# A change to a kernel

A Trainium2 kernel in raw Bass. Each change is traced through the code before it is run; then its result is given, and at the end why.

## The inputs

From the reference program:

~~~python
kernel_name = 'mk_dlrm_tower_d1_rec_r8_e086f3'
~~~

The reference program's inputs, by name, type and shape:

~~~text
dense_ctx: float32 [512, 16]
ids: int32 [512, 39]
tbl_0: float32 [125000, 16]
tbl_1: float32 [12500, 16]
tbl_2: float32 [12500, 16]
tbl_3: float32 [12500, 16]
tbl_4: float32 [1000, 16]
tbl_5: float32 [12500, 16]
tbl_6: float32 [1000, 16]
tbl_7: float32 [12500, 16]
tbl_8: float32 [125000, 16]
tbl_9: float32 [1250, 16]
tbl_10: float32 [1000, 16]
tbl_11: float32 [12500, 16]
tbl_12: float32 [1250, 16]
tbl_13: float32 [1250, 16]
tbl_14: float32 [1250, 16]
tbl_15: float32 [125000, 16]
tbl_16: float32 [1250, 16]
tbl_17: float32 [1250, 16]
tbl_18: float32 [1000, 16]
tbl_19: float32 [1250, 16]
tbl_20: float32 [1000, 16]
tbl_21: float32 [12500, 16]
tbl_22: float32 [12500, 16]
tbl_23: float32 [1250, 16]
tbl_24: float32 [1000, 16]
tbl_25: float32 [1250, 16]
tbl_26: float32 [12500, 16]
tbl_27: float32 [1000, 16]
tbl_28: float32 [1000, 16]
tbl_29: float32 [12500, 16]
tbl_30: float32 [12500, 16]
tbl_31: float32 [1250, 16]
tbl_32: float32 [12500, 16]
tbl_33: float32 [1000, 16]
tbl_34: float32 [12500, 16]
tbl_35: float32 [1000, 16]
tbl_36: float32 [12500, 16]
tbl_37: float32 [125000, 16]
tbl_38: float32 [1250, 16]
W_top1: float32 [400, 512]
b_top1: float32 [512]
W_top2: float32 [512, 256]
b_top2: float32 [256]
W_top3: float32 [256, 1]
L0_rec_f0: float32 [1521, 128]
L0_rec_f1: float32 [4992, 128]
L0_rec_f2: float32 [4992, 128]
~~~

## The kernel

This version passes the check below. Parts that the changes do not touch are left out, as marked.

~~~python
from contextlib import ExitStack
import numpy as np
import concourse.bass as bass
from concourse import mybir
BATCH, FIELDS, DIM, CROSS, CONTEXT = 512, 39, 16, 128, 16
HIDDEN1, HIDDEN2 = 512, 256
P = 128
GROUPS = P // FIELDS
GF = GROUPS * FIELDS
SPT = P // DIM
SPS = SPT * GROUPS
TILES = BATCH // SPT
STEPS = -(-TILES // GROUPS)
LAST_TILES = TILES - (STEPS - 1) * GROUPS
SHIFTS = (FIELDS + 1) // 2
PAIR_CHUNKS = -(-SHIFTS // GROUPS)
AGAIN = PAIR_CHUNKS * GROUPS - 1
FCOLS = FIELDS + 1
YF = 4
Y_CHUNKS = -(-FIELDS // YF)
Y_BANKS = 5
W1_PIECES = 6
W1_COLS = FIELDS * CROSS // W1_PIECES
FIRST_CHUNKS = 3
FIRST_GATHERS = -(-SPT // GROUPS)
FIRST_COLS = FIRST_GATHERS * GROUPS * DIM
FIRST_IDS = GROUPS * FIRST_GATHERS
WARM_UP = 23
SHIFTED = (FIELDS + PAIR_CHUNKS - 1) * GROUPS
S_BUFS = (PAIR_CHUNKS + 1) * GROUPS * P // BATCH
W2_FIELDS = 3
MLP_LOADS = 12
W2_WHOLE = 6
W2_EVERY = (FIELDS - W2_WHOLE) // W2_WHOLE
W2_LOADS = [W2_WHOLE // W2_FIELDS, 6, FIELDS // W2_FIELDS]
INIT_V, INIT_G, MULT_V, ADD_V, ADD_G = range(5)
KIND = [INIT_V, INIT_G, MULT_V, ADD_V, ADD_G, MULT_V, ADD_V, ADD_G, MULT_V, ADD_V]
SLOT = {c: i for i, c in enumerate(c for c in range(Y_CHUNKS) if KIND[c] in (ADD_V, ADD_G))}
def chunk_fields(c):
    return min(YF, FIELDS - c * YF)
PRODUCTS = sum(k != MULT_V for k in KIND)
PRODUCTS_TO = [sum(k != MULT_V for k in KIND[:c + 1]) for c in range(Y_CHUNKS)]
V_STEPS = [chunk_fields(c) if KIND[c] == MULT_V else 1 if KIND[c] == ADD_V else 0
           for c in range(Y_CHUNKS)]
V_OPS_TO = [sum(V_STEPS[:c + 1]) for c in range(Y_CHUNKS)]
V_OPS = V_OPS_TO[-1]
G_OPS_TO = [sum(k == ADD_G for k in KIND[:c + 1]) for c in range(Y_CHUNKS)]
G_OPS = G_OPS_TO[-1]
AT_ROWS = 2
AT_MULTIPLY = [2, 3, 5, 8, 11, 14, 17]
AT_SUM = [7, 10, 13, 16, 19, 22, 25]
AT_R0 = 29
AT_ROWS_FIRST = 16
AT_MULTIPLY_FIRST = [20, 21, 22, 23, 24, 25, 26]
AT_SUM_FIRST = [22, 23, 24, 25, 26, 27, 28]
AT_MULTIPLY_SECOND = [5, 6, 8, 10, 12, 14, 17]
AT_SUM_SECOND = [9, 11, 13, 15, 17, 20, 23]
FIRST_ADDS_AT = {5: 4, 8: 7}
TILE_ROWS_AT = {2: 1, 4: 2}
TILE_SPREAD_AT = {2: 1, 11: 2}
TILE_SPREAD_ON_AT = {3: 1, 12: 2}
TILE_PAIRS_AT = {3: 1, 13: 2}
TILE_PAIRS_ON_AT = {4: 1, 14: 2}
TILE_SUMS_AT = {6: 1, 15: 2}
TILE_SUMS_ON_AT = {7: 1, 17: 2}
def multiplies_at(s):
    if isinstance(s, int) and s < 2:
        return AT_MULTIPLY_SECOND if s else AT_MULTIPLY_FIRST
    return AT_MULTIPLY
def rows_at(s):
    return AT_ROWS_FIRST if isinstance(s, int) and s == 0 else AT_ROWS
def is_first(s):
    return isinstance(s, int) and s == 0
def sums_at(s):
    if isinstance(s, int) and s < 2:
        return AT_SUM_SECOND if s else AT_SUM_FIRST
    return AT_SUM
PAIR_BUFS = 3
GATHERS_BEGUN = 4
GATHERS_AT = [(4, 5), (6,), (7,), (0,), (1, 2), (3,)]
FIRST_GATHERS_AT = [
    [[(1, tuple(range(SPT)))], [], [(2, (0, 1, 2, 3))], [(2, (4, 5))], [(2, (6, 7))], []],
    [[(3, (0, 1))], [(3, (2, 3))], [(3, (4, 5))], [(3, (6, 7))], [(4, (0, 1))], [(4, (2, 3))]],
]
AT_FOLD, AT_X2 = 2, 3
AT_S = 8
R1_LATE = 2
def program(nc, ids, offsets, table, identity, spread, w0_upper, w0_lower, w1, w2, dense, wt1,
            wt1_context, bt1, wt2, bt2, wt3, out):
    f32, f32r, i32 = mybir.dt.float32, mybir.dt.float32r, mybir.dt.int32
    ALU, ACT, AX = mybir.AluOpType, mybir.ActivationFunctionType, mybir.AxisListType
    ctx = ExitStack()
    with ctx:
        def sb(name, shape, dtype):
            return ctx.enter_context(nc.sbuf_tensor(name, shape, dtype))
        def ps(name):
            return ctx.enter_context(nc.psum_tensor(name, [P, 512], f32))
        def sem(name):
            return ctx.enter_context(nc.semaphore(name))
# ... lines 100 to 102 left out
        identity_sb = sb("identity_sb", [GF, GF], f32)
        w0 = sb("w0", [GF, PAIR_CHUNKS * CROSS], f32)
        pairs = sb("pairs", [GF, PAIR_BUFS, GROUPS * P], f32)
        w1_hi = sb("w1_hi", [P, FIELDS * CROSS], f32r)
        with ExitStack() as until_layer_2:
            w1_lo = until_layer_2.enter_context(
                nc.sbuf_tensor("w1_lo", [P, FIELDS * CROSS], f32r))
        with ExitStack() as until_w2_rounded:
            w2_raw = until_w2_rounded.enter_context(
                nc.sbuf_tensor("w2_raw", [P, FIELDS * CROSS], f32))
        w2_lo = sb("w2_lo", [P, FIELDS * CROSS], f32r)
        w2_hi = w1_hi
        w2_whole = sb("w2_whole", [P, W2_WHOLE * CROSS], f32)
        wt1_sb = sb("wt1_sb", [P, 3, HIDDEN1], f32)
        wt1_context_raw = sb("wt1_context_raw", [3 * CONTEXT, HIDDEN1], f32)
        wt1_context_parts = sb("wt1_context_parts", [3 * CONTEXT, HIDDEN1], f32r)
        wt2_sb = sb("wt2_sb", [P, HIDDEN1 // P, HIDDEN2], f32)
        wt3_sb = sb("wt3_sb", [P, HIDDEN2 // P], f32)
        bt1_sb = sb("bt1_sb", [P, HIDDEN1 // P], f32)
        bt2_sb = sb("bt2_sb", [P, HIDDEN2 // P], f32)
# ... lines 123 to 125 left out
        gathered = sb("gathered", [GF, 2, P], f32)
        x0_rows = sb("x0_rows", [P, 2, GROUPS, FCOLS], f32)
        x0_diag = sb("x0_diag", [P, 2, GROUPS, SPT * FCOLS], f32)
        x1_hi = sb("x1_hi", [P, 2, GROUPS * P], f32r)
        x1_lo = sb("x1_lo", [P, 2, GROUPS * P], f32r)
        prod = sb("prod", [P, len(SLOT), YF * CROSS], f32)
        acc_v = sb("acc_v", [P, 2, YF * CROSS], f32)
        acc_g = sb("acc_g", [P, 2, YF * CROSS], f32)
        x2 = sb("x2", [P, 2, CROSS], f32)
        r0 = sb("r0", [P, BATCH], f32)
        r2 = sb("r2", [P, BATCH], f32)
        with ExitStack() as until_rounded:
            S = until_rounded.enter_context(nc.sbuf_tensor("S", [P, FCOLS, BATCH], f32))
        s_lo = sb("s_lo", [P, FCOLS, BATCH], f32r)
        S_flat = S[:, :, :].rearrange("p f b -> p (f b)")
# ... lines 141 to 150 left out
        with ExitStack() as early:
            def sb_early(name, shape, dtype):
                return early.enter_context(nc.sbuf_tensor(name, shape, dtype))
# ... lines 154 to 164 left out
        scratch = [nc.dram_tensor(f"x0_scratch{i}", [FIELDS + AGAIN, GROUPS * P], f32).ap()
# ... lines 166 to 171 left out
        rep_ready = sem("rep_ready")
        w1_loaded = [sem(f"w1_loaded{i}") for i in range(W1_PIECES)]
        mlp_loaded = sem("mlp_loaded")
        w2_loaded = [sem(f"w2_loaded{i}") for i in range(len(W2_LOADS) - 1)]
        rows_known = sem("rows_known")
        rows_taken = sem("rows_taken")
        gather_done = [sem("gather_done0"), sem("gather_done1")]
# ... lines 179 to 188 left out
        g_op = sem("g_op")
        ones_set = sem("ones_set")
        w0_ready = sem("w0_ready")
        w1_hi_ready = sem("w1_hi_ready")
        w1_lo_ready = sem("w1_lo_ready")
        transposed = sem("transposed")
        transposed_first = sem("transposed_first")
        rows_copied = sem("rows_copied")
        pairs_ready = sem("pairs_ready")
        pairs_used = sem("pairs_used")
# ... lines 199 to 203 left out
        v_op = sem("v_op")
        folded = sem("folded")
        x2_ready = sem("x2_ready")
        s_made = sem("s_made")
# ... lines 208 to 217 left out
        def loads_to(s):
            return s * 2 * 16 - 16
        def gathers_to(par, pair):
            return (pair + par) * SPT * 16
        def tile_parts(s):
            return s + GROUPS
        def writes_to(par, pair):
            return (pair + par) * 2 * 16
        def pair_rows(c):
            return GF
        def wait(engine, semaphore, value):
            if not isinstance(value, int) or value > 0:
                engine.wait_ge(semaphore, value)
        def y_bank(c):
            return y_ps[c % Y_BANKS]
        def rep_bank(t):
            return (y_ps[0] if t == 0 else s_ps)[0:GF, 0:P]
        def shifted_place(c):
            if c < FIRST_CHUNKS:
                return s_ps[0:GF, (c + 1) * P:(c + 2) * P]
            return rows_ps[0:GF, (c - FIRST_CHUNKS) * P:(c - FIRST_CHUNKS + 1) * P]
        def wait_chunk_used(engine, c, n):
            if KIND[c] == MULT_V:
                wait(engine, v_op, n * V_OPS + V_OPS_TO[c])
            else:
                wait(engine, prod_ready, n * PRODUCTS + PRODUCTS_TO[c])
        def tiles_of(s):
            return LAST_TILES if isinstance(s, int) and s == STEPS - 1 else GROUPS
        def has(s, ahead):
            return not isinstance(s, int) or s + ahead < STEPS
        def run_steps(engine, step, last_pairs=1):
            step(0, 0, 0)
            step(1, 1, 0)
            with engine.Fori(1, STEPS // 2 - last_pairs) as k:
                step(k * 2, 0, k)
                step(k * 2 + 1, 1, k)
            for s in range(STEPS - 2 * last_pairs, STEPS):
                step(s, s % 2, s // 2)
        block = ctx.enter_context(nc.Block())
        @block.sync
        def _(sp):
# ... lines 259 to 267 left out
                sp.dma_start(w1_raw[:, i * cols:(i + 1) * cols],
                             w1[:, i * cols:(i + 1) * cols]).then_inc(w1_loaded[i], 16)
            def load_later():
                for dst, src in ((wt1_sb[:, :, :], wt1), (wt2_sb[:, :, :], wt2),
                                 (wt3_sb[:, :], wt3), (bt1_sb[:, :], bt1), (bt2_sb[:, :], bt2),
                                 (w2_whole[:, :], w2[:, 0:W2_WHOLE * CROSS])):
                    sp.dma_start(dst, src).then_inc(mlp_loaded, 16)
                for i in range(3):
                    rows = slice(i * CONTEXT, (i + 1) * CONTEXT)
                    sp.dma_start(wt1_context_raw[rows, :], wt1_context).then_inc(mlp_loaded, 16)
                    sp.dma_start(dense_raw[rows, :], dense).then_inc(mlp_loaded, 16)
            def to_scratch_and_back(s, par, pair):
                sp.wait_ge(gather_done[par], gathers_to(par, pair))
# ... lines 281 to 304 left out
            def diag(s, par, pair):
                sp.wait_ge(rows_copied, tile_parts(s))
                sp.sem_inc(sp_waits_over, 1)
                wait(sp, s_made, (s - 1) * GROUPS)
                sp.sem_inc(sp_waits_over, 1)
                for b in range(SPT):
                    rows = slice(b * DIM, (b + 1) * DIM)
                    sp.dma_start(x0_diag[rows, par, :, b * FCOLS:(b + 1) * FCOLS],
                                 x0_rows[rows, par, :, :]).then_inc(diag_loaded[par], 16)
# ... lines 314 to 326 left out
            diag(STEPS - 1, 1, STEPS // 2 - 1)
            sp.wait_ge(y_for_scalar, TILES * PRODUCTS)
            sp.wait_ge(y_for_vector, TILES * (Y_CHUNKS - PRODUCTS))
            for i in range(len(W2_LOADS) - 1):
                cols = slice(W2_LOADS[i] * W2_FIELDS * CROSS, W2_LOADS[i + 1] * W2_FIELDS * CROSS)
                sp.dma_start(w2_raw[:, cols], w2[:, cols]).then_inc(w2_loaded[i], 16)
            sp.wait_ge(y_ready, 1)
            sp.dma_start(out, y_sb[:, :]).then_inc(out_written, 16)
            sp.wait_ge(out_written, 16)
        @block.gpsimd
        def _(gp):
            def take_rows(s, par, pair):
                wait(gp, gather_done[par], gathers_to(par, pair - 1))
                gp.sem_inc(waits_over, 1)
                nc.gpsimd.tensor_copy(
                    rows_now[:, par, :],
                    rows_sb[:, bass.ds(s * SPT + FIRST_IDS - SPT, SPT)]).then_inc(rows_taken, 1)
            def gather(s, par, pair, which):
                gp.wait_ge(rows_taken, s)
                wait(gp, transposed, s - 2)
                wait(gp, scratch_written[par], writes_to(par, pair - 1))
                gp.sem_inc(waits_over, 1)
                for r in which:
                    nc.gpsimd.indirect_dma_start(
                        out=gathered[:, par, r * DIM:(r + 1) * DIM], out_offset=None, in_=table,
                        in_offset=bass.IndirectOffsetOnAxis(ap=rows_now[:, par, r:r + 1], axis=0),
                    ).then_inc(gather_done[par], 16)
            def add(s, par, t, c):
                n, tp = s * GROUPS + t, (par * GROUPS + t) % 2
                width = chunk_fields(c) * CROSS
                gp.wait_ge(prod_ready, n * PRODUCTS + PRODUCTS_TO[c])
                wait(gp, g_op, n * G_OPS + G_OPS_TO[c] - 1)
                nc.gpsimd.tensor_tensor(acc_g[:, tp, 0:width], acc_g[:, tp, 0:width],
                                        prod[:, SLOT[c], 0:width], ALU.add).then_inc(g_op, 1)
            def step(s, par, pair):
                for t in range(tiles_of(s)):
                    for i, c in enumerate(c for c in range(Y_CHUNKS) if KIND[c] == ADD_G):
                        if i < 2:
                            at = t * 2 + i
                            if isinstance(s, int) and s < 2:
                                for of, which in FIRST_GATHERS_AT[s][at]:
                                    if which[0] == 0:
                                        take_rows(of, of % 2, of // 2)
                                    gather(of, of % 2, of // 2, which)
                            elif GATHERS_AT[at][0] >= GATHERS_BEGUN:
                                if has(s, 2):
                                    gather(s + 2, par, pair + 1, GATHERS_AT[at])
                            elif has(s, 3):
                                if GATHERS_AT[at][0] == 0:
                                    take_rows(s + 3, 1 - par, pair + 1 + par)
                                gather(s + 3, 1 - par, pair + 1 + par, GATHERS_AT[at])
                        if not is_first(s) or t > 0:
                            add(s, par, t, c)
            gp.wait_ge(ids_loaded, 32)
            nc.gpsimd.tensor_tensor(rows_sb[:, :], ids_sb[:, :],
                                    offsets_sb[:, :].to_broadcast(
                                        [GF, FIRST_IDS + (STEPS - 1) * SPT]),
                                    ALU.add).then_inc(rows_known, 1)
            gp.wait_ge(rows_known, 1)
            for r in range(FIRST_IDS):
                nc.gpsimd.indirect_dma_start(
# ... lines 388 to 390 left out
                if r == FIRST_GATHERS - 1:
                    gp.sem_inc(first_begun, 1)
            run_steps(gp, step, 2)
            for i in range(W2_LOADS[0], FIELDS // W2_FIELDS):
                cols = slice(i * W2_FIELDS * CROSS, (i + 1) * W2_FIELDS * CROSS)
                gp.wait_ge(w2_hi_ready, i - W2_LOADS[0] + 1)
                nc.gpsimd.tensor_tensor(
                    w2_lo[:, cols], w2_raw[:, cols],
                    w2_hi[:, cols], ALU.subtract).then_inc(w2_lo_ready, 1)
        @block.scalar
        def _(act):
            def copy_rows(s, par, pair):
                tiles = tiles_of(s)
                act.wait_ge(transposed, s)
                wait(act, v_op, (s - 1) * GROUPS * V_OPS)
                wait(act, diag_loaded[par], pair * SPT * 16)
                nc.scalar.activation(
                    x0_rows[:, par, 0:tiles, 0:FIELDS],
                    rows_ps[:, 0:GF].rearrange("p (f t) -> p t f", t=GROUPS)[:, 0:tiles, :],
                    ACT.Copy).then_inc(rows_copied, 1)
            def round_x1(s, par):
                width = tiles_of(s) * P
                act.wait_ge(pairs_used, s * PAIR_CHUNKS)
                nc.scalar.activation(x1_hi[:, par, 0:width], x1_ps[:, 0:width],
                                     ACT.Copy).then_inc(x1_hi_ready, 1)
            def copy_rep(t):
                act.wait_ge(x0_spread, t * 3 + (1 if t == 0 else 2))
                wait(act, first_pairs, t * 2)
                nc.scalar.activation(first_rep, rep_bank(t), ACT.Copy).then_inc(rep_ready, 1)
            def copy_tile_rows(t):
                act.wait_ge(transposed_first, t + 1)
                nc.scalar.activation(x0_rows[:, 0, t, 0:FIELDS],
                                     x1_ps[:, GROUPS * P:GROUPS * P + FIELDS],
                                     ACT.Copy).then_inc(rows_copied, 1)
            def round_tile(t):
                act.wait_ge(first_summed, t + 1)
                cols = slice(t * P, (t + 1) * P)
                nc.scalar.activation(x1_hi[:, 0, cols], x1_ps[:, cols],
                                     ACT.Copy).then_inc(x1_hi_ready, 1)
            def copy_s(s, t):
                n = s * GROUPS + t
                act.wait_ge(s_made, n + 1)
                nc.scalar.activation(
                    S[:, :, bass.ds(s * SPS + t * SPT, SPT)],
                    s_ps[:, 0:SPT * FCOLS].rearrange("p (b f) -> p f b", f=FCOLS),
                    ACT.Copy).then_inc(s_copied, 1)
# ... lines 437 to 455 left out
            def step(s, par, pair):
                if not is_first(s):
                    act.wait_ge(rows_copied, tile_parts(s))
                for t in range(tiles_of(s)):
                    if is_first(s):
                        act.wait_ge(rows_copied, t + 1)
                    for c in range(Y_CHUNKS):
                        at = t * Y_CHUNKS + c
                        if KIND[c] != MULT_V:
                            multiply(s, par, t, c)
                        if is_first(s):
                            if at in TILE_ROWS_AT:
                                copy_tile_rows(TILE_ROWS_AT[at])
                            if at in TILE_SPREAD_AT:
                                copy_rep(TILE_SPREAD_AT[at])
                            if at in TILE_SUMS_ON_AT:
                                round_tile(TILE_SUMS_ON_AT[at])
                        if has(s, 1):
                            if at == rows_at(s):
                                copy_rows(s + 1, 1 - par, pair + par)
                            if at == sums_at(s)[-1]:
                                round_x1(s + 1, 1 - par)
                        if c == AT_S:
                            if t > 0:
                                copy_s(s, t - 1)
                            elif not isinstance(s, int) or s > 0:
                                copy_s(s - 1, GROUPS - 1)
            nc.scalar.dma_start(offsets_sb[:, :], offsets).then_inc(ids_loaded, 16)
            def round_w1(i):
                cols = slice(i * W1_COLS, (i + 1) * W1_COLS)
                act.wait_ge(w1_loaded[i], 16)
                nc.scalar.activation(w1_hi[:, cols], w1_raw[:, cols],
                                     ACT.Copy).then_inc(w1_hi_ready, 1)
            round_w1(0)
            copy_rep(0)
            act.wait_ge(ones_set, 1)
            copy_tile_rows(0)
            round_w1(1)
            round_tile(0)
            for i in range(2, W1_PIECES):
                round_w1(i)
            run_steps(act, step)
            def round_w2(i):
                cols = slice(i * W2_FIELDS * CROSS, (i + 1) * W2_FIELDS * CROSS)
                if i in W2_LOADS:
                    act.wait_ge(w2_loaded[W2_LOADS.index(i)], 16)
                nc.scalar.activation(w2_hi[:, cols], w2_raw[:, cols],
                                     ACT.Copy).then_inc(w2_hi_ready, 1)
            act.wait_ge(mlp_loaded, MLP_LOADS * 16)
            nc.scalar.activation(wt1_context_parts[:, :], wt1_context_raw[:, :],
                                 ACT.Copy).then_inc(context_rounded, 1)
            nc.scalar.activation(dense_parts[:, :], dense_raw[:, :],
                                 ACT.Copy).then_inc(context_rounded, 1)
            copy_s(STEPS - 1, LAST_TILES - 1)
            act.wait_ge(pairs_used, (STEPS - 1) * PAIR_CHUNKS)
            act.wait_ge(s_copied, TILES)
            for f in range(W2_WHOLE, FIELDS):
                i = f - W2_WHOLE
# ... lines 514 to 529 left out
        def _(dve):
            def multiply_pairs(s, par, c):
                width, rows, buf = tiles_of(s) * P, pair_rows(c), c % PAIR_BUFS
                begin = c * GROUPS * P
                shifted = x0_shifted[0:rows, begin:begin + width]
                if isinstance(s, int) and s == 1 and c < FIRST_CHUNKS:
                    dve.wait_ge(x0_first_loaded, 2 * 16)
                else:
                    dve.wait_ge(x0_loaded, loads_to(s))
                if c >= PAIR_BUFS:
                    dve.wait_ge(pairs_used, (s - 1) * PAIR_CHUNKS + c - PAIR_BUFS + 1)
                elif isinstance(s, int) and s == 1:
                    dve.wait_ge(first_summed, GROUPS)
                else:
                    dve.wait_ge(pairs_used, (s - 2) * PAIR_CHUNKS + max(
                        i for i in range(PAIR_CHUNKS) if i % PAIR_BUFS == c) + 1)
                nc.vector.tensor_tensor(pairs[0:rows, buf, 0:width], x0_rep[0:rows, 0:width],
                                        shifted, ALU.mult).then_inc(pairs_ready, 1)
            def expand_tile(t):
                dve.wait_ge(first_done[t], FIRST_GATHERS * 16)
                shape = [GF, FIRST_GATHERS, GROUPS, DIM]
                into = by_tile[:, t * FIRST_COLS:(t + 1) * FIRST_COLS]
                rows = first_gathered[:, t * FIRST_GATHERS * DIM:(t + 1) * FIRST_GATHERS * DIM]
                nc.vector.tensor_tensor(
                    into.rearrange("p (g j d) -> p g j d", g=FIRST_GATHERS, j=GROUPS),
                    rows.rearrange("p (g d) -> p g d", d=DIM).unsqueeze(2).to_broadcast(shape),
                    group_mask.unsqueeze(1).unsqueeze(3).to_broadcast(shape),
                    ALU.mult).then_inc(by_tile_ready, 1)
            def multiply_tile(t, begin, end):
                dve.wait_ge(rep_ready, t + 1)
                dve.wait_ge(x0_spread, t * 3 + (2 if begin == 0 else 3))
                wait(dve, first_summed, t)
                bank = s_ps[0:GF, P:4 * P] if begin == 0 else rows_ps[0:GF, :]
                count = end - begin
                nc.vector.tensor_tensor(
                    pairs_flat[:, begin * P:end * P].rearrange("p (c w) -> p c w", w=P),
                    bank.rearrange("p (c w) -> p c w", w=P),
                    first_rep.unsqueeze(1).to_broadcast([GF, count, P]),
                    ALU.mult).then_inc(first_pairs, 1)
            def rest_of_tile(t):
                cols = slice(t * P, (t + 1) * P)
                dve.wait_ge(x1_hi_ready, t + 1)
                nc.vector.tensor_tensor(x1_lo[:, 0, cols], x1_ps[:, cols], x1_hi[:, 0, cols],
                                        ALU.subtract).then_inc(x1_lo_ready, 1)
            def sum_tile(t):
                nc.vector.tensor_reduce(
                    r0[:, t * SPT:(t + 1) * SPT],
                    x1_ps[:, t * P:(t + 1) * P].rearrange("p (b d) -> p b d", d=DIM),
                    axis=AX.X, op=ALU.add).then_inc(r0_ready, 1)
            def rest_of_x1(s, par):
                width = tiles_of(s) * P
                dve.wait_ge(x1_hi_ready, tile_parts(s))
                nc.vector.tensor_tensor(x1_lo[:, par, 0:width], x1_ps[:, 0:width],
                                        x1_hi[:, par, 0:width], ALU.subtract).then_inc(x1_lo_ready, 1)
            def sum_x1(s, par):
                tiles = tiles_of(s)
                nc.vector.tensor_reduce(
                    r0[:, bass.ds(s * SPS, tiles * SPT)],
                    x1_ps[:, 0:tiles * P].rearrange("p (b d) -> p b d", d=DIM),
                    axis=AX.X, op=ALU.add).then_inc(r0_ready, 1)
            def steps_on(lane, c):
                before = max((i for i in range(c) if V_STEPS[i]), default=None)
                if before is None:
                    return 0
                done = lane + 1 if KIND[before] == MULT_V else 1
                return V_OPS_TO[before] - V_STEPS[before] + done
            def accumulate(s, par, t, c):
                n, tp = s * GROUPS + t, (par * GROUPS + t) % 2
                if KIND[c] == MULT_V:
                    dve.wait_ge(y_for_vector, n * (Y_CHUNKS - PRODUCTS) + c + 1 - PRODUCTS_TO[c])
                    dve.wait_ge(prod_ready, n * PRODUCTS + PRODUCTS_TO[0])
                    for i in range(chunk_fields(c)):
# ... lines 602 to 604 left out
                        nc.vector.scalar_tensor_tensor(
                            lane, y_bank(c)[:, i * CROSS:(i + 1) * CROSS],
                            x0_rows[:, par, t, f:f + 1], lane, ALU.mult, ALU.add).then_inc(v_op, 1)
                else:
                    dve.wait_ge(prod_ready, n * PRODUCTS + PRODUCTS_TO[c])
                    lanes = slice(0, chunk_fields(c) * CROSS)
                    dve.wait_ge(v_op, n * V_OPS + steps_on(chunk_fields(c) - 1, c))
                    nc.vector.tensor_tensor(acc_v[:, tp, lanes], acc_v[:, tp, lanes],
                                            prod[:, SLOT[c], lanes], ALU.add).then_inc(v_op, 1)
            def add_product(c):
                width = chunk_fields(c) * CROSS
                dve.wait_ge(prod_ready, PRODUCTS_TO[c])
                wait(dve, g_op, G_OPS_TO[c] - 1)
                nc.vector.tensor_tensor(acc_g[:, 0, 0:width], acc_g[:, 0, 0:width],
                                        prod[:, SLOT[c], 0:width], ALU.add).then_inc(g_op, 1)
            def merge(n, tp):
                dve.wait_ge(v_op, (n + 1) * V_OPS)
                dve.wait_ge(g_op, (n + 1) * G_OPS)
                nc.vector.tensor_tensor(acc_v[:, tp, :], acc_v[:, tp, :], acc_g[:, tp, :],
                                        ALU.add).then_inc(folded, 1)
            def fold(n, tp):
                dve.wait_ge(folded, n * 2 + 1)
                nc.vector.tensor_tensor(acc_v[:, tp, 0:2 * CROSS], acc_v[:, tp, 0:2 * CROSS],
                                        acc_v[:, tp, 2 * CROSS:4 * CROSS], ALU.add).then_inc(folded, 1)
            def make_x2(n, tp):
                dve.wait_ge(folded, n * 2 + 2)
                wait(dve, s_made, n - 1)
                nc.vector.tensor_tensor(x2[:, tp, :], acc_v[:, tp, 0:CROSS],
                                        acc_v[:, tp, CROSS:2 * CROSS], ALU.add).then_inc(x2_ready, 1)
            def rest_of_w1(i):
                cols = slice(i * W1_COLS, (i + 1) * W1_COLS)
                dve.wait_ge(w1_hi_ready, i + 1)
                nc.vector.tensor_tensor(w1_lo[:, cols], w1_raw[:, cols], w1_hi[:, cols],
                                        ALU.subtract).then_inc(w1_lo_ready, 1)
            def step(s, par, pair):
                if not is_first(s):
                    dve.wait_ge(rows_copied, tile_parts(s))
                for t in range(tiles_of(s)):
                    if is_first(s):
                        dve.wait_ge(rows_copied, t + 1)
                    for c in range(Y_CHUNKS):
                        at = t * Y_CHUNKS + c
                        if KIND[c] in (MULT_V, ADD_V):
                            accumulate(s, par, t, c)
                        if is_first(s):
                            if at in TILE_PAIRS_AT:
                                multiply_tile(TILE_PAIRS_AT[at], 0, FIRST_CHUNKS)
                            if at in TILE_PAIRS_ON_AT:
                                multiply_tile(TILE_PAIRS_ON_AT[at], FIRST_CHUNKS, PAIR_CHUNKS)
                            if at in FIRST_ADDS_AT:
                                add_product(FIRST_ADDS_AT[at])
                            if at in TILE_SUMS_ON_AT:
                                rest_of_tile(TILE_SUMS_ON_AT[at])
                                sum_tile(TILE_SUMS_ON_AT[at])
                        n, before = s * GROUPS + t, (par * GROUPS + t + 1) % 2
                        if c == AT_FOLD and (t or not isinstance(s, int) or s):
                            fold(n - 1, before)
                        if c == AT_X2 and (t or not isinstance(s, int) or s):
                            make_x2(n - 1, before)
                        if has(s, 1):
                            if at in multiplies_at(s):
                                multiply_pairs(s + 1, 1 - par, multiplies_at(s).index(at))
                            if at == sums_at(s)[-1]:
                                rest_of_x1(s + 1, 1 - par)
                            if at == AT_R0:
                                sum_x1(s + 1, 1 - par)
                    merge(n, (par * GROUPS + t) % 2)
            nc.vector.memset(x0_rows[:, :, :, FIELDS:FCOLS], 1.0).then_inc(ones_set, 1)
            nc.vector.memset(x0_diag[:, :, :, :], 0.0).then_inc(diag_cleared, 1)
            dve.wait_ge(w0_loaded, 32)
            nc.vector.tensor_tensor(w0[:, :], w0_raw[0], w0_raw[1], ALU.add).then_inc(w0_ready, 1)
            dve.wait_ge(spread_loaded, 16)
            expand_tile(0)
# ... lines 678 to 714 left out
        def _(pe):
            mm = nc.tensor.matmul
            def transpose_rows(s, par, pair):
                pe.wait_ge(gather_done[par], gathers_to(par, pair))
                if isinstance(s, int) and s == 1:
                    pe.wait_ge(first_pairs, GROUPS * 2)
                else:
                    pe.wait_ge(rows_copied, tile_parts(s - 1))
                nc.tensor.transpose(rows_ps[:, 0:GF], gathered[:, par, :],
                                    identity_sb[:, :]).then_inc(transposed, 1)
            def sum_pairs(s, par, c):
                width, rows, i = tiles_of(s) * P, pair_rows(c), (s - 1) * PAIR_CHUNKS + c
                if c == 0:
                    pe.wait_ge(r0_ready, tile_parts(s - 1))
                out, buf = x1_ps[:, 0:width], c % PAIR_BUFS
                w = slice(c * CROSS, (c + 1) * CROSS)
                first, final = c == 0, c == PAIR_CHUNKS - 1
                pe.wait_ge(pairs_ready, i + 1)
                mm(out, w0[0:rows, w], pairs[0:rows, buf, 0:width], start=first,
                   stop=final).then_inc(pairs_used, 1)
            def y_chunk(s, par, t, c):
                n, width = s * GROUPS + t, chunk_fields(c) * CROSS
                if c >= Y_BANKS:
                    wait_chunk_used(pe, c - Y_BANKS, n)
                elif not isinstance(n, int) or n > 0:
                    wait_chunk_used(pe, c + Y_CHUNKS - Y_BANKS, n - 1)
                if isinstance(s, int) and s == 0 and t == 0:
                    pe.wait_ge(w1_lo_ready, -(-(c * YF * CROSS + width) // W1_COLS))
                y = y_bank(c)[:, 0:width]
                w = slice(c * YF * CROSS, c * YF * CROSS + width)
                hi, lo = x1_hi[:, par, t * P:(t + 1) * P], x1_lo[:, par, t * P:(t + 1) * P]
                mm(y, hi, w1_hi[:, w], start=True, stop=False)
                mm(y, hi, w1_lo[:, w], start=False, stop=False)
                mm(y, lo, w1_hi[:, w], start=False, stop=True).then_inc(
                    y_for_vector if KIND[c] == MULT_V else y_for_scalar, 1)
            def make_s(s, par, pair, t):
                n, tp = s * GROUPS + t, (par * GROUPS + t) % 2
                pe.wait_ge(x2_ready, n + 1)
                pe.wait_ge(diag_loaded[par], (pair + 1) * SPT * 16)
                wait(pe, s_copied, n)
                if isinstance(n, int) and n == 0:
                    pe.wait_ge(first_pairs, GROUPS * 2 - 1)
                mm(s_ps[:, 0:SPT * FCOLS], x2[:, tp, :], x0_diag[:, par, t, :],
                   start=True, stop=True).then_inc(s_made, 1)
            def step(s, par, pair):
                if not is_first(s):
                    pe.wait_ge(x1_hi_ready, tile_parts(s))
                    pe.wait_ge(x1_lo_ready, tile_parts(s))
                for t in range(tiles_of(s)):
                    if is_first(s):
                        pe.wait_ge(x1_hi_ready, t + 1)
                        pe.wait_ge(x1_lo_ready, t + 1)
                    for c in range(Y_CHUNKS):
                        at = t * Y_CHUNKS + c
                        y_chunk(s, par, t, c)
                        if is_first(s):
                            if at in TILE_ROWS_AT:
                                tile_rows(TILE_ROWS_AT[at])
                            if at in TILE_SPREAD_AT:
                                repeat_tile(TILE_SPREAD_AT[at])
                                shift_tile(TILE_SPREAD_AT[at], 0, FIRST_CHUNKS)
                            if at in TILE_SPREAD_ON_AT:
                                shift_tile(TILE_SPREAD_ON_AT[at], FIRST_CHUNKS, PAIR_CHUNKS)
                            if at in TILE_SUMS_AT:
                                sum_tile_pairs(TILE_SUMS_AT[at], 0, FIRST_CHUNKS)
                            if at in TILE_SUMS_ON_AT:
                                sum_tile_pairs(TILE_SUMS_ON_AT[at], FIRST_CHUNKS, PAIR_CHUNKS)
                        if has(s, 1):
                            if at == rows_at(s):
                                transpose_rows(s + 1, 1 - par, pair + par)
                            if at in sums_at(s):
                                sum_pairs(s + 1, 1 - par, sums_at(s).index(at))
                        if c == AT_S:
                            if t > 0:
                                make_s(s, par, pair, t - 1)
                            elif not isinstance(s, int) or s > 0:
                                make_s(s - 1, 1 - par, pair - 1 + par, GROUPS - 1)
            def tile_cols(t):
                return by_tile[:, t * FIRST_COLS:t * FIRST_COLS + P]
            def tile_rows(t):
                pe.wait_ge(by_tile_ready, t + 1)
                wait(pe, rows_copied, t)
                if t > 0:
                    pe.wait_ge(r0_ready, 1)
                mm(x1_ps[:, GROUPS * P:GROUPS * P + FIELDS], tile_cols(t),
                   repeated_to[:, 0:GF:GROUPS], start=True, stop=True).then_inc(transposed_first, 1)
            def repeat_tile(t):
                if t > 0:
                    pe.wait_ge(first_pairs, t * 2 - 1)
                mm(rep_bank(t), repeated_to, tile_cols(t), start=True,
                   stop=True).then_inc(x0_spread, 1)
            def shift_tile(t, begin, end):
                wait(pe, first_pairs, t * 2 - 1 if begin == 0 else t * 2)
                for c in range(begin, end):
                    last = mm(shifted_place(c), shifted_to[:, c * GROUPS:c * GROUPS + GF],
                              tile_cols(t), start=True, stop=True)
                last.then_inc(x0_spread, 1)
# ... lines 812 to 837 left out
            def units_of(m):
                return slice(m * P, (m + 1) * P)
            def hidden_from_r0(m):
                mm(h_ps[m][:, :], wt1_sb[:, 0, units_of(m)], r0[:, :], start=True, stop=False)
            def hidden_from_r1(m):
                mm(h_ps[m][:, :], wt1_sb[:, 1, units_of(m)], S[:, FIELDS, :], start=False, stop=False)
# ... lines 844 to 860 left out
            for f in range(W2_WHOLE, FIELDS):
# ... lines 862 to 866 left out
                last = mm(r2_ps[:, :], w2_hi[:, w], s_lo[:, f, :],
                          start=False, stop=f == FIELDS - 1)
                last.then_inc(r2_made if f == FIELDS - 1 else s_used, 1)
                if i % W2_EVERY == W2_EVERY - 1:
                    whole = i // W2_EVERY
# ... lines 872 to 876 left out
            for m in range(HIDDEN1 // P):
                mm(h_ps[m][:, :], wt1_sb[:, 2, m * P:(m + 1) * P], r2[:, :],
                   start=False, stop=True).then_inc(h1_made, 1)
            for k in range(HIDDEN1 // P):
                pe.wait_ge(h1_ready[k % 2], k // 2 + 1)
                for m in range(HIDDEN2 // P):
                    last = mm(h2_ps[m][:, :], wt2_sb[:, k, m * P:(m + 1) * P], h1[:, k, :],
# ... lines 884 to 890 left out
            last.then_inc(y_made, 1)
def pair_layout(w0):
    w0 = w0.reshape(FIELDS, FIELDS, CROSS)
    upper = np.zeros((FIELDS, GROUPS, PAIR_CHUNKS, CROSS), np.float32)
    lower = np.zeros((FIELDS, GROUPS, PAIR_CHUNKS, CROSS), np.float32)
    f = np.arange(FIELDS)
    for s in range(SHIFTS):
        j, c = s // PAIR_CHUNKS, s % PAIR_CHUNKS
        upper[:, j, c] = w0[f, (f + s) % FIELDS]
        if s:
            lower[:, j, c] = w0[(f + s) % FIELDS, f]
    return upper.reshape(GF, -1), lower.reshape(GF, -1)
def kernel(**inputs):
# ... lines 904 to 911 left out
    first = np.minimum(np.arange(FIRST_GATHERS)[:, None] * GROUPS + np.arange(GROUPS), SPT - 1)
    first = ids[:SPS].reshape(GROUPS, SPT, FIELDS)[:, first]
    first = first.transpose(3, 2, 0, 1).reshape(GF, FIRST_IDS)
# ... lines 915 to 919 left out
    at = np.arange(SHIFTED)
# ... lines 921 to 923 left out
    def by_g(w):
        return w.reshape(FIELDS, CROSS, CROSS).transpose(1, 0, 2)
    wt1 = x["W_top1"]
# ... lines 927 to 946 left out
    args = [nc.dram_tensor(k, v.shape, mybir.dt.from_np(v.dtype), kind="ExternalInput").ap()
            for k, v in arrays.items()]
    out = nc.dram_tensor("out_y", (1, BATCH), mybir.dt.float32, kind="ExternalOutput").ap()
# ... lines 950 to 953 left out
~~~

## The check

Each version is built for the chip and then run in the instruction-level simulator with its race detector on. The run must end, and the outputs must be finite and agree with the reference within bounds. A version can fail by a data race, a semaphore race, a deadlock, NaN or inf, wrong values, a read of memory that it has not written, or a refusal by the build. The simulator fills memory that was never written with NaN and refuses most reads of bytes that still belong to an earlier tile. The race detector takes semaphore waits and drains, with what follows from them, as order. Queue order serves between TensorE's matmuls and transposes, except in the row-tile case below; on another engine it does not order a compute instruction's write after an earlier compute instruction's read, whatever the distance. It also counts as data races, when nothing orders them, two engines on one PSUM bank and 32-partition quadrant, reads included; two matmuls from different row tiles of one tiling mode into one bank and quadrant; and two Pool instructions in which different Q7 cores both read or both write the same 16 partitions, the cores being counted from each operand's start partition. A wait on an engine's compute instruction covers its earlier compute instructions. Most reads of SBUF or PSUM bytes last written under another tensor's name are refused, padding included.

## Change 1, to the kernel above

~~~diff
--- before.py
+++ after.py
@@ -29,7 +29,7 @@
 SHIFTED = (FIELDS + PAIR_CHUNKS - 1) * GROUPS
 S_BUFS = (PAIR_CHUNKS + 1) * GROUPS * P // BATCH
 W2_FIELDS = 3
-MLP_LOADS = 12
+MLP_LOADS = 11
 W2_WHOLE = 6
 W2_EVERY = (FIELDS - W2_WHOLE) // W2_WHOLE
 W2_LOADS = [W2_WHOLE // W2_FIELDS, 6, FIELDS // W2_FIELDS]
@@ -82,7 +82,10 @@
     [[(1, tuple(range(SPT)))], [], [(2, (0, 1, 2, 3))], [(2, (4, 5))], [(2, (6, 7))], []],
     [[(3, (0, 1))], [(3, (2, 3))], [(3, (4, 5))], [(3, (6, 7))], [(4, (0, 1))], [(4, (2, 3))]],
 ]
-AT_FOLD, AT_X2 = 2, 3
+AT_FOLD, AT_X2 = 4, 5
+SPLIT = [2, 5]
+AT_HIGH = [6, 15]
+AT_REST = [7, 16]
 AT_S = 8
 R1_LATE = 2
 def program(nc, ids, offsets, table, identity, spread, w0_upper, w0_lower, w1, w2, dense, wt1,
@@ -103,6 +106,10 @@
         identity_sb = sb("identity_sb", [GF, GF], f32)
         w0 = sb("w0", [GF, PAIR_CHUNKS * CROSS], f32)
         pairs = sb("pairs", [GF, PAIR_BUFS, GROUPS * P], f32)
+        w0_hi = sb("w0_hi", [GF, len(SPLIT), CROSS], f32r)
+        w0_lo = sb("w0_lo", [GF, len(SPLIT), CROSS], f32r)
+        pairs_hi = sb("pairs_hi", [GF, GROUPS * P], f32r)
+        pairs_lo = sb("pairs_lo", [GF, GROUPS * P], f32r)
         w1_hi = sb("w1_hi", [P, FIELDS * CROSS], f32r)
         with ExitStack() as until_layer_2:
             w1_lo = until_layer_2.enter_context(
@@ -114,9 +121,7 @@
         w2_hi = w1_hi
         w2_whole = sb("w2_whole", [P, W2_WHOLE * CROSS], f32)
         wt1_sb = sb("wt1_sb", [P, 3, HIDDEN1], f32)
-        wt1_context_raw = sb("wt1_context_raw", [3 * CONTEXT, HIDDEN1], f32)
         wt1_context_parts = sb("wt1_context_parts", [3 * CONTEXT, HIDDEN1], f32r)
-        wt2_sb = sb("wt2_sb", [P, HIDDEN1 // P, HIDDEN2], f32)
         wt3_sb = sb("wt3_sb", [P, HIDDEN2 // P], f32)
         bt1_sb = sb("bt1_sb", [P, HIDDEN1 // P], f32)
         bt2_sb = sb("bt2_sb", [P, HIDDEN2 // P], f32)
@@ -126,6 +131,8 @@
         gathered = sb("gathered", [GF, 2, P], f32)
         x0_rows = sb("x0_rows", [P, 2, GROUPS, FCOLS], f32)
         x0_diag = sb("x0_diag", [P, 2, GROUPS, SPT * FCOLS], f32)
+        wt2_sb = x0_diag[:, :, :, :].rearrange("p i t w -> p (i t w)")[
+            :, 0:HIDDEN1 // P * HIDDEN2].rearrange("p (k m) -> p k m", m=HIDDEN2)
         x1_hi = sb("x1_hi", [P, 2, GROUPS * P], f32r)
         x1_lo = sb("x1_lo", [P, 2, GROUPS * P], f32r)
         prod = sb("prod", [P, len(SLOT), YF * CROSS], f32)
@@ -134,6 +141,7 @@
         x2 = sb("x2", [P, 2, CROSS], f32)
         r0 = sb("r0", [P, BATCH], f32)
         r2 = sb("r2", [P, BATCH], f32)
+        wt1_context_raw = r2[0:3 * CONTEXT, :]
         with ExitStack() as until_rounded:
             S = until_rounded.enter_context(nc.sbuf_tensor("S", [P, FCOLS, BATCH], f32))
         s_lo = sb("s_lo", [P, FCOLS, BATCH], f32r)
@@ -172,6 +180,7 @@
         rep_ready = sem("rep_ready")
         w1_loaded = [sem(f"w1_loaded{i}") for i in range(W1_PIECES)]
         mlp_loaded = sem("mlp_loaded")
+        wt2_loaded = sem("wt2_loaded")
         w2_loaded = [sem(f"w2_loaded{i}") for i in range(len(W2_LOADS) - 1)]
         rows_known = sem("rows_known")
         rows_taken = sem("rows_taken")
@@ -189,6 +198,8 @@
         g_op = sem("g_op")
         ones_set = sem("ones_set")
         w0_ready = sem("w0_ready")
+        w0_hi_ready, w0_lo_ready = sem("w0_hi_ready"), sem("w0_lo_ready")
+        pairs_hi_ready, pairs_lo_ready = sem("pairs_hi_ready"), sem("pairs_lo_ready")
         w1_hi_ready = sem("w1_hi_ready")
         w1_lo_ready = sem("w1_lo_ready")
         transposed = sem("transposed")
@@ -225,6 +236,10 @@
             return (pair + par) * 2 * 16
         def pair_rows(c):
             return GF
+        def splits_to(s, k):
+            return (s - 3) * len(SPLIT) + k + 1
+        def is_split(s):
+            return not isinstance(s, int) or s > 2
         def wait(engine, semaphore, value):
             if not isinstance(value, int) or value > 0:
                 engine.wait_ge(semaphore, value)
@@ -268,8 +283,7 @@
                 sp.dma_start(w1_raw[:, i * cols:(i + 1) * cols],
                              w1[:, i * cols:(i + 1) * cols]).then_inc(w1_loaded[i], 16)
             def load_later():
-                for dst, src in ((wt1_sb[:, :, :], wt1), (wt2_sb[:, :, :], wt2),
-                                 (wt3_sb[:, :], wt3), (bt1_sb[:, :], bt1), (bt2_sb[:, :], bt2),
+                for dst, src in ((wt1_sb[:, :, :], wt1), (wt3_sb[:, :], wt3), (bt1_sb[:, :], bt1), (bt2_sb[:, :], bt2),
                                  (w2_whole[:, :], w2[:, 0:W2_WHOLE * CROSS])):
                     sp.dma_start(dst, src).then_inc(mlp_loaded, 16)
                 for i in range(3):
@@ -330,6 +344,8 @@
             for i in range(len(W2_LOADS) - 1):
                 cols = slice(W2_LOADS[i] * W2_FIELDS * CROSS, W2_LOADS[i + 1] * W2_FIELDS * CROSS)
                 sp.dma_start(w2_raw[:, cols], w2[:, cols]).then_inc(w2_loaded[i], 16)
+            sp.wait_ge(s_made, TILES)
+            sp.dma_start(wt2_sb, wt2).then_inc(wt2_loaded, 16)
             sp.wait_ge(y_ready, 1)
             sp.dma_start(out, y_sb[:, :]).then_inc(out_written, 16)
             sp.wait_ge(out_written, 16)
@@ -358,8 +374,17 @@
                 wait(gp, g_op, n * G_OPS + G_OPS_TO[c] - 1)
                 nc.gpsimd.tensor_tensor(acc_g[:, tp, 0:width], acc_g[:, tp, 0:width],
                                         prod[:, SLOT[c], 0:width], ALU.add).then_inc(g_op, 1)
+            def merge(n, tp):
+                wait(gp, v_op, (n + 1) * V_OPS)
+                wait(gp, g_op, (n + 1) * G_OPS)
+                nc.gpsimd.tensor_tensor(acc_v[:, tp, :], acc_v[:, tp, :], acc_g[:, tp, :],
+                                        ALU.add).then_inc(folded, 1)
             def step(s, par, pair):
                 for t in range(tiles_of(s)):
+                    n, before = s * GROUPS + t, (par * GROUPS + t + 1) % 2
+                    begun = isinstance(s, int) and s < 2
+                    if begun and (t or s):
+                        merge(n - 1, before)
                     for i, c in enumerate(c for c in range(Y_CHUNKS) if KIND[c] == ADD_G):
                         if i < 2:
                             at = t * 2 + i
@@ -375,6 +400,8 @@
                                 if GATHERS_AT[at][0] == 0:
                                     take_rows(s + 3, 1 - par, pair + 1 + par)
                                 gather(s + 3, 1 - par, pair + 1 + par, GATHERS_AT[at])
+                        if i == 0 and not begun:
+                            merge(n - 1, before)
                         if not is_first(s) or t > 0:
                             add(s, par, t, c)
             gp.wait_ge(ids_loaded, 32)
@@ -391,6 +418,7 @@
                 if r == FIRST_GATHERS - 1:
                     gp.sem_inc(first_begun, 1)
             run_steps(gp, step, 2)
+            merge(TILES - 1, (TILES - 1) % 2)
             for i in range(W2_LOADS[0], FIELDS // W2_FIELDS):
                 cols = slice(i * W2_FIELDS * CROSS, (i + 1) * W2_FIELDS * CROSS)
                 gp.wait_ge(w2_hi_ready, i - W2_LOADS[0] + 1)
@@ -413,6 +441,13 @@
                 act.wait_ge(pairs_used, s * PAIR_CHUNKS)
                 nc.scalar.activation(x1_hi[:, par, 0:width], x1_ps[:, 0:width],
                                      ACT.Copy).then_inc(x1_hi_ready, 1)
+            def round_pairs(s, k):
+                c, width = SPLIT[k], tiles_of(s) * P
+                act.wait_ge(pairs_ready, (s - 1) * PAIR_CHUNKS + c + 1)
+                before = SPLIT[k - 1] + 1 if k else SPLIT[-1] + 1 - PAIR_CHUNKS
+                act.wait_ge(pairs_used, (s - 1) * PAIR_CHUNKS + before)
+                nc.scalar.activation(pairs_hi[:, 0:width], pairs[:, c % PAIR_BUFS, 0:width],
+                                     ACT.Copy).then_inc(pairs_hi_ready, 1)
             def copy_rep(t):
                 act.wait_ge(x0_spread, t * 3 + (1 if t == 0 else 2))
                 wait(act, first_pairs, t * 2)
@@ -473,6 +508,8 @@
                         if has(s, 1):
                             if at == rows_at(s):
                                 copy_rows(s + 1, 1 - par, pair + par)
+                            if at in AT_HIGH and is_split(s + 1):
+                                round_pairs(s + 1, AT_HIGH.index(at))
                             if at == sums_at(s)[-1]:
                                 round_x1(s + 1, 1 - par)
                         if c == AT_S:
@@ -494,6 +531,9 @@
             round_tile(0)
             for i in range(2, W1_PIECES):
                 round_w1(i)
+            nc.scalar.activation(
+                w0_hi[:, :, :], w0[:, :].rearrange("p (c h) -> p c h", h=CROSS)[:, 2:6:3, :],
+                ACT.Copy).then_inc(w0_hi_ready, 1)
             run_steps(act, step)
             def round_w2(i):
                 cols = slice(i * W2_FIELDS * CROSS, (i + 1) * W2_FIELDS * CROSS)
@@ -545,6 +585,17 @@
                         i for i in range(PAIR_CHUNKS) if i % PAIR_BUFS == c) + 1)
                 nc.vector.tensor_tensor(pairs[0:rows, buf, 0:width], x0_rep[0:rows, 0:width],
                                         shifted, ALU.mult).then_inc(pairs_ready, 1)
+            def rest_of_pairs(s, k):
+                c, width = SPLIT[k], tiles_of(s) * P
+                dve.wait_ge(pairs_hi_ready, splits_to(s, k))
+                nc.vector.tensor_tensor(pairs_lo[:, 0:width], pairs[:, c % PAIR_BUFS, 0:width],
+                                        pairs_hi[:, 0:width],
+                                        ALU.subtract).then_inc(pairs_lo_ready, 1)
+            def rest_of_w0():
+                dve.wait_ge(w0_hi_ready, 1)
+                nc.vector.tensor_tensor(
+                    w0_lo[:, :, :], w0[:, :].rearrange("p (c h) -> p c h", h=CROSS)[:, 2:6:3, :],
+                    w0_hi[:, :, :], ALU.subtract).then_inc(w0_lo_ready, 1)
             def expand_tile(t):
                 dve.wait_ge(first_done[t], FIRST_GATHERS * 16)
                 shape = [GF, FIRST_GATHERS, GROUPS, DIM]
@@ -617,11 +668,6 @@
                 wait(dve, g_op, G_OPS_TO[c] - 1)
                 nc.vector.tensor_tensor(acc_g[:, 0, 0:width], acc_g[:, 0, 0:width],
                                         prod[:, SLOT[c], 0:width], ALU.add).then_inc(g_op, 1)
-            def merge(n, tp):
-                dve.wait_ge(v_op, (n + 1) * V_OPS)
-                dve.wait_ge(g_op, (n + 1) * G_OPS)
-                nc.vector.tensor_tensor(acc_v[:, tp, :], acc_v[:, tp, :], acc_g[:, tp, :],
-                                        ALU.add).then_inc(folded, 1)
             def fold(n, tp):
                 dve.wait_ge(folded, n * 2 + 1)
                 nc.vector.tensor_tensor(acc_v[:, tp, 0:2 * CROSS], acc_v[:, tp, 0:2 * CROSS],
@@ -661,14 +707,17 @@
                             fold(n - 1, before)
                         if c == AT_X2 and (t or not isinstance(s, int) or s):
                             make_x2(n - 1, before)
+                        if is_first(s) and at == AT_R0:
+                            rest_of_w0()
                         if has(s, 1):
+                            if at in AT_REST and is_split(s + 1):
+                                rest_of_pairs(s + 1, AT_REST.index(at))
                             if at in multiplies_at(s):
                                 multiply_pairs(s + 1, 1 - par, multiplies_at(s).index(at))
                             if at == sums_at(s)[-1]:
                                 rest_of_x1(s + 1, 1 - par)
                             if at == AT_R0:
                                 sum_x1(s + 1, 1 - par)
-                    merge(n, (par * GROUPS + t) % 2)
             nc.vector.memset(x0_rows[:, :, :, FIELDS:FCOLS], 1.0).then_inc(ones_set, 1)
             nc.vector.memset(x0_diag[:, :, :, :], 0.0).then_inc(diag_cleared, 1)
             dve.wait_ge(w0_loaded, 32)
@@ -729,9 +778,19 @@
                 out, buf = x1_ps[:, 0:width], c % PAIR_BUFS
                 w = slice(c * CROSS, (c + 1) * CROSS)
                 first, final = c == 0, c == PAIR_CHUNKS - 1
-                pe.wait_ge(pairs_ready, i + 1)
-                mm(out, w0[0:rows, w], pairs[0:rows, buf, 0:width], start=first,
-                   stop=final).then_inc(pairs_used, 1)
+                if c in SPLIT and is_split(s):
+                    k = SPLIT.index(c)
+                    pe.wait_ge(pairs_lo_ready, splits_to(s, k))
+                    hi, lo = pairs_hi[0:rows, 0:width], pairs_lo[0:rows, 0:width]
+                    mm(out, w0_hi[0:rows, k, :], hi, start=first, stop=False)
+                    mm(out, w0_lo[0:rows, k, :], hi, start=False, stop=False)
+                    mm(out, w0_hi[0:rows, k, :], lo, start=False, stop=final).then_inc(pairs_used, 1)
+                else:
+                    pe.wait_ge(pairs_ready, i + 1)
+                    if isinstance(s, int) and s == 2:
+                        pe.wait_ge(w0_lo_ready, 1)
+                    mm(out, w0[0:rows, w], pairs[0:rows, buf, 0:width], start=first,
+                       stop=final).then_inc(pairs_used, 1)
             def y_chunk(s, par, t, c):
                 n, width = s * GROUPS + t, chunk_fields(c) * CROSS
                 if c >= Y_BANKS:
@@ -877,6 +936,7 @@
             for m in range(HIDDEN1 // P):
                 mm(h_ps[m][:, :], wt1_sb[:, 2, m * P:(m + 1) * P], r2[:, :],
                    start=False, stop=True).then_inc(h1_made, 1)
+            pe.wait_ge(wt2_loaded, 16)
             for k in range(HIDDEN1 // P):
                 pe.wait_ge(h1_ready[k % 2], k // 2 + 1)
                 for m in range(HIDDEN2 // P):
~~~

### Trace

1. Hunks in order.
 - MLP_LOADS goes 12 to 11.
 - AT_FOLD and AT_X2 move to 4 and 5. SPLIT, AT_HIGH and AT_REST are new.
 - New f32r tensors are w0_hi, w0_lo, pairs_hi and pairs_lo.
 - wt1_context_raw becomes r2[0:48]. wt2_sb becomes a view of x0_diag.
 - New semaphores are wt2_loaded and four split semaphores. Helpers splits_to and is_split are added.
 - SP: wt2 leaves load_later and is loaded after s_made.
 - Pool: merge arrives from Vector.
 - Scalar: round_pairs and the w0_hi copy.
 - Vector: rest_of_pairs, rest_of_w0, merge removed.
 - PE: split matmuls and a wt2 wait.

2. Sizes. GROUPS=3, GF=117, TILES=64, STEPS=22, LAST_TILES=1, PAIR_CHUNKS=7. V_OPS = 3*4+3 = 15 and G_OPS = 2. Per partition the new tensors add 1024+1024+1536+1536 = 5120 bytes. Removed are 2048+4096 = 6144. The total shrinks by 1024, and later tensors keep their relative places.

3. MLP_LOADS. load_later now has 5 loads plus 3*2, which is 11. The Scalar wait of 11*16 is met exactly by all of them.

4. Context in r2. DMAs fill r2 rows 0..47 by 512 columns, which fits [48, 512]. Scalar reads after mlp_loaded. Could the result written into r2 overtake that read? The writing line is left out, but r2's value needs r2_made. PE gets there only through w2_hi pieces, which Scalar issues after both context activations. A wait on those covers the earlier read.

5. wt2 in x0_diag. The view needs 4*256 = 1024 of 2*3*320 = 1920 floats, contiguous after the rearrange, and under the tensor's own name. SP issues it after `sp.wait_ge(s_made, TILES)`. Make_s number 64 is the last reader. Each make_s waited `diag_loaded[par], (pair + 1) * SPT * 16`, so both parities' final writes have landed: 11*128 for par 0 at step 20 and for par 1 at step 21. PE waits wt2_loaded 16 before using it. Does s_made 64 depend on a later SP instruction? It needs x2_ready and diag_loaded, whose DMAs were issued earlier. No cycle.

6. Merge on Pool, counts. Step 0, t=1 calls merge(0): v_op>=15, g_op>=2. Tile 0's g_op increments come from Vector's add_product for chunks 4 and 7. A middle trip s=2, t=0 calls merge(5) with v_op>=90 and g_op>=12. The final step s=21 has one tile: merge(62) inside, then merge(63) with tp 1. `(par*GROUPS+t)%2` for s=21 is also 1. Every tile is merged once. Operands are SBUF only, legal for Pool, all starting at partition 0.

7. folded now has two incrementing engines. Merge(n) brings 2n+1, fold(n) brings 2n+2. Can merge(n+1) arrive before fold(n), or satisfy make_x2(n)'s wait for 2n+2? Merge(n+1) waits v_op>=(n+2)*15, and tile n+1's last v_op comes at chunk 9. Vector issues fold(n) at chunk 4 and make_x2(n) at chunk 5 of that tile. The wait on a chunk-9 instruction covers both, so increments and waits are one chain.

8. Pool read-after-write. The Trainium skill warns that consecutive Pool instructions are no barrier between Q7 cores; merge waits g_op (n+1)*2, which covers its adds. acc_v is covered by v_op, and the Scalar init reaches it through Vector's prod_ready waits. Vector's fold waits for the merge. The next Scalar init of acc_g[tp] or acc_v[tp] lies in `multiply`, partly left out; its wait is not visible. If it waits on folded or x2_ready, it covers the Pool merge; a wait on v_op alone, for the merged tile's own count, would not. No printed line shows the latter.

9. Deadlock through Pool order. In steps from 2 on, gather precedes merge at i=0. At t=2 the gather of step s+3 waits transposed>=s+1 and the scratch writes. The take_rows and gather at t=1, i=1 already need the same counts for transposed, and they stand before add of chunk 7, which the old merge also required. PE's transpose for s+1 is at position 2. At t=0 the gather of s+2 waits transposed>=s, done in the previous step. In steps 0 and 1 merge stands first: merge(0) follows the issue of gathers for step 1, which Vector needs at positions 20 on; gathers for step 2 end at step 0, t=2, before merge(2). Closed.

10. w0 split. `[:, 2:6:3, :]` picks chunks 2 and 5, matching SPLIT. Does Scalar know w0 is written? The copy has no wait of its own. Vector issues the w0 add before expand_tile(0). PE's tile_rows(0) waits by_tile_ready, and Scalar's copy_tile_rows(0) waits transposed_first. That orders the read. Vector subtracts after w0_hi_ready. PE waits w0_lo_ready at s==2, which is a plain int when called from step 1, before any split.

11. Which steps split. Steps 0 and 1 prepare s=1 and 2, unsplit. The loop starts at k=1, preparing 3 symbolically, so is_split is true. splits_to(3,0)=1, (3,1)=2, (21,1)=38 = 19*2. All three engines use the same test, and step 20 has positions up to 29.

12. pairs_hi reuse. For k=0, before = 6-7 = -1: pairs_used >= (s-1)*7-1, the count after chunk 5 of s-1. At s=3 that is 13. For k=1, before=3: chunk 2 of this step is finished. The finishing matmul waited pairs_lo_ready, so Vector's read of pairs_hi is finished too. pairs_lo's overwrite waits pairs_hi_ready, which inherits the same wait.

13. pairs buffer 2 itself. Chunk 5 overwrites chunk 2 after pairs_used (s-1)*7+3. That matmul follows lo, which follows hi, so both new readers are done. The next step's chunk 2 waits chunk 5 in the same way.

14. Progress of the split. Vector multiplies chunk 2 at 5, Scalar rounds at 6, Vector subtracts at 7, PE sums at 13. Chunk 5: Vector at 14 (after PE's 13), Scalar at 15, Vector at 16, PE at 22. Scalar's chunk-6 multiply is issued before round_pairs at 6, so Vector's accumulate(6) gets its product. Vector's fold at 14 needs only tile t=0's work from Pool. No backward wait.

15. Matmul form. Both operands are f32r, written as f32r by Scalar or Vector, K=117, width 384 or 128. Group flags: c=0 starts in plain f32, c=2 and 5 accumulate, c=6 stops. Output stays in one bank of x1_ps. Only lo*lo is dropped, as in y_chunk, so precision should hold.

16. Later fold and x2. PE's make_s at chunk 8 waits x2_ready from chunk 5, which is still earlier. Scalar's copy_s follows make_s. After the loop, merge(63) precedes Pool's w2 work, and the tail's fold can proceed.

17. Weighing. No printed line yields a fault. The riskiest new access is Pool's merge of acc_v and acc_g; v_op, g_op and the folded chain close it in print, with only the unseen init wait in `multiply` left as residue. The forecast is a pass.

Verdict before the run: it passes the check (chance of passing: 82 in 100).

### Result

The version passed the check. It also gave the right result on a Trainium2 chip.

## Why change 1 passed

A near version deadlocked:

~~~text
DeadlockException: Deadlock detected!
simulate(): machine quiescent with 18 timeline(s) still parked — deadlock:
  Core 0: ACT waits for DVE, DVE waits for ACT.
  The program has branches, so an instruction said to be still to come may never run.
  Core 0: ACT is stuck at I-1133 (EventSemaphore, just before kernel.py:449): pairs_ready (Sem148) is 9 and must be >= 10. DVE I-2334 (TensorTensor, kernel.py:586) would add 1, but comes 7 instructions after I-2321, where DVE is stuck; 25 more instructions would add to it.
[cut]
~~~

From that version to this one:

~~~diff
--- before.py
+++ after.py
@@ -238,7 +238,7 @@
             return GF
         def splits_to(s, k):
-            return (s - 2) * len(SPLIT) + k + 1
+            return (s - 3) * len(SPLIT) + k + 1
         def is_split(s):
-            return not isinstance(s, int) or s > 1
+            return not isinstance(s, int) or s > 2
         def wait(engine, semaphore, value):
             if not isinstance(value, int) or value > 0:
@@ -782,6 +782,4 @@
                     k = SPLIT.index(c)
                     pe.wait_ge(pairs_lo_ready, splits_to(s, k))
-                    if isinstance(s, int) and s == 2:
-                        pe.wait_ge(w0_lo_ready, 1)
                     hi, lo = pairs_hi[0:rows, 0:width], pairs_lo[0:rows, 0:width]
                     mm(out, w0_hi[0:rows, k, :], hi, start=first, stop=False)
@@ -790,4 +788,6 @@
                 else:
                     pe.wait_ge(pairs_ready, i + 1)
+                    if isinstance(s, int) and s == 2:
+                        pe.wait_ge(w0_lo_ready, 1)
                     mm(out, w0[0:rows, w], pairs[0:rows, buf, 0:width], start=first,
                        stop=final).then_inc(pairs_used, 1)
~~~

The easiest place to break was where splitting begins. `round_pairs` and `rest_of_pairs` use fixed positions, `AT_HIGH = [6, 15]` and `AT_REST = [7, 16]`, while the product they need is made at `multiplies_at(s)`.

Under `AT_MULTIPLY`, Vector issues chunk 2 at position 5 and chunk 5 at 14, before Scalar rounds at 6 and 15. Step 1 instead uses `AT_MULTIPLY_SECOND = [5, 6, 8, 10, 12, 14, 17]`, where chunk 2 comes at 8. The line that keeps this right is `return not isinstance(s, int) or s > 2`: step 1 prepares group 2 unsplit, and the first split group, 3, is prepared in step 2 with `AT_MULTIPLY`.

The near version had `s > 1`. In step 1, Scalar at 6 waited for `pairs_ready` of (2 - 1) * 7 + 2 + 1 = 10. Seven products of group 1 and chunks 0 and 1 of group 2 give the 9 in the message. Vector, likely at I-2321, waited at 7 for `pairs_hi_ready`, ahead of the multiply at 8, likely I-2334. Each engine waited for the other.

The deciding rule comes from the code's wait order: an engine stopped at a wait does not reach its later increment. The message confirms it. `splits_to` subtracts 3 so that group 3 counts from 1.

The trace in hindsight. The forecast was right. Steps 11 and 14 decide it together: step 11 shows that groups 1 and 2 stay unsplit, and step 14 shows 5, 6, 7, 13 and 14, 15, 16, 22 in order. Step 14 did not set `AT_MULTIPLY_SECOND` beside `AT_HIGH`, so the narrow margin at step 1, chunk 2 at 8, went unnamed; step 17 ranked the Pool merge as riskiest instead. The recounted 15, 90, 12, 13, 38, 1920 and 5120 agree with the code. Step 8 rested on the left-out part of `multiply`, and step 4 on left-out tail lines; the passing check reported no race there. The chip run gave the right result.

To carry over. When new cross-engine work sits at fixed positions in an unrolled schedule, compare those positions with every table that places its producer, the tables of the first steps included, and check from which step the work is switched on.
